# A change to a kernel

A Trainium2 kernel in Tile for eight cores. Each change is traced through the code before it is run; then its result is given, and at the end why.

## The inputs

From the reference program:

~~~python
kernel_name = 'mk_decoder_preln_d1_seqx_r4_251c52'
~~~

The reference program's inputs, by name, type and shape, before any split over the cores:

~~~text
x: bfloat16 [4, 1024, 256]
ctx_1024: bfloat16 [4, 77, 256]
L0_attn_qkv_w: bfloat16 [768, 256]
L0_attn_qkv_b: bfloat16 [768]
L0_attn_proj_w: bfloat16 [256, 256]
L0_attn_proj_b: bfloat16 [256]
L0_xattn_Wk: bfloat16 [256, 256]
L0_xattn_Wv: bfloat16 [256, 256]
L0_xattn_bv: bfloat16 [256]
L0_xattn_Wq: bfloat16 [256, 256]
L0_xattn_bq: bfloat16 [256]
L0_xattn_Wo: bfloat16 [256, 256]
L0_xattn_bo: bfloat16 [256]
L0_ffn_norm_weight: bfloat16 [256]
L0_ffn_router_w: bfloat16 [8, 256]
L0_ffn_router_b: bfloat16 [8]
L0_ffn_fc1_w: bfloat16 [8, 1024, 256]
L0_ffn_fc1_b: bfloat16 [8, 1024]
L0_ffn_fc2_w: bfloat16 [8, 256, 1024]
L0_ffn_fc2_b: bfloat16 [8, 256]
~~~

## The kernel

This version passes the check below. Parts that the changes do not touch are left out, as marked.

~~~python
import numpy as np
import ml_dtypes
import concourse.bass as bass
import concourse.tile as tile
from contextlib import ExitStack
from concourse import mybir
from concourse.libnrt import PhysicalAddress, get_dma_mask_from_physical, logical_to_physical_core_id
F32 = mybir.dt.float32
BF = mybir.dt.bfloat16
FH = mybir.dt.float16
AF = mybir.ActivationFunctionType
OP = mybir.AluOpType
AX = mybir.AxisListType
GROUPS = [list(range(8))]
CAP = 96
SHIFT = 64.0
NIT = 5
T1 = [-32.0, -24.0, -16.0, -12.0, -9.0, -7.0, -6.0, -5.0, -4.25, -3.5, -3.0, -2.5, -2.0, -1.5, -1.0, -0.5]
XW = 266
def input_shard_spec():
    b = ("core_a", "core_b")
    e = ("core_a", "core_b", "hbm")
    return {
        "x": (b, None, None),
        "ctx_1024": (b, None, None),
        "L0_ffn_fc1_w": (e, None, None),
        "L0_ffn_fc2_w": (e, None, None),
    }
def _tables():
# ... lines 30 to 39 left out
    for half in range(2):
        a, b = half * 512 + own, (1 - half) * 512 + oth
        res.append(np.concatenate([np.tile(m[i].T, (8, 1)) for i in (a, b) for m in (cos, sin)], 1))
    return np.ascontiguousarray(np.stack(res).astype(np.float16))
def _u16(a, dt):
    return np.ascontiguousarray(np.asarray(a).astype(dt)).view(np.uint16)
def _body(tc, ins, out, shared, safe, flag):
# ... lines 47 to 50 left out
    NCE, NCL = ce_d.shape[1], cl_d.shape[1]
    with ExitStack() as es:
        cpool = es.enter_context(tc.sbuf_pool(name="consts", bufs=1))
# ... lines 54 to 59 left out
        def bank3(name, shape, dt):
            return pp.tile(shape, dt, name=name, tag="S")
        def bank1(name, shape, dt, tag):
            return pq.tile(shape, dt, name=name, tag=tag)
        cet = cpool.tile([128, NCE], BF, name="cet")
        nc.scalar.dma_start(out=cet[:], in_=ce_d[:, :])
        x_sb = cpool.tile([128, 8, 256], BF, name="x_sb")
        xo = x_d[0, bass.ds(half * 512, 512), :].rearrange("(a S t) d -> S a (t d)", a=16, S=8)
        nc.sync.dma_start(out=x_sb[:, 0:4, :].rearrange("p t d -> p (t d)"), in_=xo)
        wq_sb = cpool.tile([128, 6, 256], BF, name="wq_sb", tag="tH")
        nc.sync.dma_start(out=wq_sb[:], in_=ins["L0_attn_qkv_w"][:, :].rearrange("(i p) d -> p i d", p=128))
        tab = cpool.tile([128, 4, 512], FH, name="tab")
# ... lines 72 to 75 left out
        qkb = cpool.tile([4, 128], BF, name="qkb")
# ... lines 77 to 80 left out
        ME, MO = mem_[:, 0:1], mem_[:, 1:2]
        vrow = cpool.tile([4, 4, 32], BF, name="vrow")
# ... lines 83 to 86 left out
        wp_sb = cpool.tile([128, 2, 256], BF, name="wp_sb")
        nc.sync.dma_start(out=wp_sb[:], in_=ins["L0_attn_proj_w"][:, :].rearrange("(i p) d -> p i d", p=128))
        pb_b = cpool.tile([128, 256], BF, name="pb_b")
        nc.sync.dma_start(out=pb_b[:], in_=ins["L0_attn_proj_b"][:].unsqueeze(0).to_broadcast([128, 256]))
        w1_sb = cpool.tile([128, 8, 256], BF, name="w1_sb", tag="tC")
        nc.sync.dma_start(out=w1_sb[:], in_=ins["L0_ffn_fc1_w"][0, :, :].rearrange("(i p) d -> p i d", p=128))
        w2_sb = cpool.tile([128, 2, 1024], BF, name="w2_sb", tag="tD")
        nc.sync.dma_start(out=w2_sb[:], in_=ins["L0_ffn_fc2_w"][0, :, :].rearrange("(i p) d -> p i d", p=128))
        clt = cpool.tile([128, NCL], BF, name="clt")
# ... lines 96 to 98 left out
        IOTA = clt[:, 384:384 + CAP].bitcast(FH)
        o = 384 + CAP
        MTH, MTHN = clt[:, o:o + 17].bitcast(FH), clt[:, o + 17:o + 34].bitcast(FH)
        clf = clt[:, o + 34:].bitcast(F32)
        THR0, NT = clf[:, 0:1], 51 + 34 * (NIT - 1)
        FIRST = clf[:, 1:52].rearrange("p (v c) -> p v c", c=17)
        NEXT = clf[:, 52:1 + NT].rearrange("p (k v c) -> p k v c", v=2, c=17)
        I_f, SLOT = clf[:, 1 + NT:129 + NT], clf[:, 129 + NT:132 + NT]
        ctx_sb = cpool.tile([77, 256], BF, name="ctx_sb")
        nc.sync.dma_start(out=ctx_sb[:], in_=ins["ctx_1024"][0, :, :])
        xw = {}
        for n in ("Wk", "Wv", "Wq", "Wo"):
            xw[n] = cpool.tile([128, 2, 257], BF, name="x" + n)
            nc.sync.dma_start(out=xw[n][:, :, 0:256], in_=ins["L0_xattn_" + n][:, :].rearrange("(i p) d -> p i d", p=128))
        xrow = cpool.tile([2, 2, 128], BF, name="xrow")
        nc.sync.dma_start(out=xrow[0:1], in_=ins["L0_xattn_bq"][:].unsqueeze(0).rearrange("a (i p) -> a i p", p=128))
        nc.sync.dma_start(out=xrow[1:2], in_=ins["L0_xattn_bv"][:].unsqueeze(0).rearrange("a (i p) -> a i p", p=128))
        bo_row = cpool.tile([1, 256], BF, name="bo_row")
        nc.sync.dma_start(out=bo_row[:], in_=ins["L0_xattn_bo"][:].unsqueeze(0))
        nw_row = cpool.tile([2, 128], BF, name="nw_row")
        nc.sync.dma_start(out=nw_row[:], in_=ins["L0_ffn_norm_weight"][:].rearrange("(i p) -> i p", p=128))
        rw_sb = cpool.tile([8, 256], BF, name="rw_sb")
        nc.sync.dma_start(out=rw_sb[:], in_=ins["L0_ffn_router_w"][:, :])
        nw8 = cpool.tile([8, 256], BF, name="nw8")
        nc.sync.dma_start(out=nw8[:], in_=ins["L0_ffn_norm_weight"][:].unsqueeze(0).to_broadcast([8, 256]))
        rb_b = cpool.tile([128, 8], BF, name="rb_b")
        nc.sync.dma_start(out=rb_b[:], in_=ins["L0_ffn_router_b"][:].unsqueeze(0).to_broadcast([128, 8]))
        b1_sb = cpool.tile([64, 128], BF, name="b1_sb")
        nc.sync.dma_start(out=b1_sb[:], in_=ins["L0_ffn_fc1_b"][:, :].rearrange("e (f p) -> (e f) p", p=128))
        if safe:
            b2_sb = cpool.tile([8, 256], BF, name="b2_sb")
            nc.sync.dma_start(out=b2_sb[:], in_=ins["L0_ffn_fc2_b"][:, :])
        if not safe:
            b2d = cpool.tile([32, 4, 256], BF, name="b2d")
# ... lines 133 to 135 left out
        vaug = cpool.tile([128, 8, 16, 32], BF, name="vaug", tag="tG")
        nc.gpsimd.memset(vaug[:, :, :, 17:32], 0.0)
        nc.gpsimd.memset(vaug[:, :, :, 16:17], 1.0)
        wpad = cpool.tile([128, 2, 4, 4, 32], BF, name="wpad")
        nc.gpsimd.memset(wpad[:], 0.0)
        anorm = []
        for i in range(2):
            a = cpool.tile([128, 8, 32], BF, name=f"an{i}")
            nc.gpsimd.memset(a[:], 0.0)
            anorm.append(a)
        epsb = cpool.tile([128, 2], F32, name="epsb")
# ... lines 147 to 151 left out
        warm = cpool.tile([128, 512], BF, name="warm")
# ... lines 153 to 156 left out
        xh = cpool.tile([128, 8, 256], FH, name="xh", tag="tA")
        xT = [cpool.tile([128, 2, 512], FH, name=f"xT{hb}", tag=f"tB{hb}") for hb in range(2)]
        def ln_stats(src, dst):
            st = wpool.tile([128, 6], F32, name="bnst")
            nc.vector.bn_stats(out=st[:], in_=src)
            nc.vector.bn_aggr(out=dst, in_=st[:])
        def ln1_norm(hb):
            mv = cpool.tile([128, 4, 2], F32, name=f"mv{hb}")
            rs = cpool.tile([128, 4], F32, name=f"rs{hb}")
# ... lines 166 to 170 left out
            if na:
                nm = cpool.tile([128, 4], F32, name=f"nm{hb}")
# ... lines 173 to 180 left out
        WT = cpool.tile([128, 2, 768], BF, name="WT")
        WR = cpool.tile([128, 2, 512], BF, name="WR")
# ... lines 183 to 195 left out
        def side_wt1():
            p = bank1("pwB", [128, 4, 2, 128], BF, "M")
            for i, ci in enumerate((1, 3)):
                for dh in range(2):
                    nc.tensor.transpose(p[:, i, dh, :], wq_sb[:, ci, dh * 128:(dh + 1) * 128], I_bf)
                    nc.tensor.transpose(p[:, 2 + i, dh, :], wq_sb[:, ci, dh * 128:(dh + 1) * 128], P_bf)
            for i, ci in enumerate((1, 3)):
                nc.vector.tensor_copy(WT[:, :, ci * 128:(ci + 1) * 128], p[:, i, :, :])
                nc.vector.tensor_copy(WR[:, :, ci * 128:(ci + 1) * 128], p[:, 2 + i, :, :])
        pb_ = bank1("pbias", [128, 8], F32, "O")
        nc.tensor.matmul(pb_[:, 0:4], lhsT=qkb[:], rhs=I_bf[0:4, 0:4], start=True, stop=True)
        bcol = cpool.tile([128, 8], F32, name="bcol")
        bcb = cpool.tile([128, 4], BF, name="bcb")
# ... lines 209 to 212 left out
        def ln1_t(hb):
            pt = bank3(f"pxt{hb}", [128, 2, 512], FH)
            for i in range(4):
                for dh in range(2):
                    nc.tensor.transpose(pt[:, dh, i * 128:(i + 1) * 128], xh[:, 4 * hb + i, dh * 128:(dh + 1) * 128], I_h)
            nc.scalar.copy(xT[hb][:, 0, :], pt[:, 0, :])
            if hb == 0:
                nc.vector.tensor_copy(xT[hb][:, 1, :], pt[:, 1, :])
            else:
                nc.scalar.copy(xT[hb][:, 1, :], pt[:, 1, :])
        Qm = {}
        KT = {}
        rst = {}
        def rope_a(which, hh, ti, tag="M"):
            col, bi = (0, hh) if which == "q" else (256, 2 + hh)
            c0 = col + 128 * hh
            a = bank1("pa", [128, 512], F32, tag)
            for dh in range(2):
                nc.tensor.matmul(a[:], lhsT=WT[:, dh, c0:c0 + 128], rhs=xT[ti][:, dh, :], start=(dh == 0), stop=(dh == 1))
            t1 = wpool.tile([128, 512], FH, name="t1")
            nc.vector.scalar_tensor_tensor(out=t1[:], in0=a[:], scalar=bcol[:, bi:bi + 1], in1=tab[:, 2 * ti, :], op0=OP.add, op1=OP.mult)
            rst[which, hh, ti] = t1
        def rope_b(which, hh, ti, early=False, tag="M"):
# ... lines 236 to 241 left out
            t2 = wpool.tile([128, 512], FH, name="t2")
            if early:
                rb = wpool.tile([128, 512], FH, name="rb")
# ... lines 245 to 248 left out
            if which == "q":
                qr = wpool.tile([128, 512], FH, name="qr")
                nc.vector.tensor_tensor(out=qr[:], in0=t1[:], in1=t2[:], op=OP.add)
                for par in range(2):
                    q = cpool.tile([128, 512], FH, name=f"q{hh}{par}", tag=f"tQ{hh}{par}")
                    (nc.vector if par == 0 else nc.gpsimd).tensor_scalar(out=q[:], in0=qr[:], scalar1=(ME if par == 0 else MO), scalar2=None, op0=OP.mult)
                    Qm[(hh, par)] = q
            else:
                k = cpool.tile([128, 512], FH, name=f"k{hh}{ti}", tag=f"tK{hh}{ti}")
                nc.vector.tensor_tensor(out=k[:], in0=t1[:], in1=t2[:], op=OP.add)
                KT[(hh, ti)] = k
        def proj_v(kt2, eng, tag="M"):
            pv = bank1("pv", [128, 2, 256], F32, tag)
            for k in range(2):
                kt = kt2 * 2 + k
                for dh in range(2):
                    nc.tensor.matmul(pv[:, k, :], lhsT=xT[kt // 4][:, dh, (kt % 4) * 128:(kt % 4 + 1) * 128], rhs=WT[:, dh, 512:768],
                                     start=(dh == 0), stop=(dh == 1))
            dst, src = vaug[:, kt2 * 2:kt2 * 2 + 2, :, 0:16], pv[:].rearrange("p k (h d) -> p k h d", d=16)
            if eng is nc.scalar:
                nc.scalar.copy(dst, src)
            else:
                nc.vector.tensor_copy(dst, src)
# ... lines 272 to 277 left out
        AT = [[cpool.tile([128, 256], BF, name=f"AT{qc}{qd}") for qd in range(4)] for qc in range(2)]
        rall = [cpool.tile([128, 4, 8], F32, name=f"rall{qc}") for qc in range(2)]
# ... lines 280 to 283 left out
        def emit_s(g):
            s = bank3("s", [128, 3, 2, 256], F32)
            for k in range(2):
                for u, (qc, hh, par, kp, j) in enumerate(groups[g]):
                    kt = 2 * kp + k
                    nc.tensor.matmul(s[:, u, k, :], lhsT=KT[(hh, kt // 4)][32 * j:32 * j + 32, (kt % 4) * 128:(kt % 4 + 1) * 128],
                                     rhs=Qm[(hh, par)][32 * j:32 * j + 32, qc * 256:(qc + 1) * 256], start=True, stop=not safe)
                    if safe:
                        h = 8 * hh + 2 * j + par
                        nc.tensor.matmul(s[:, u, k, :], lhsT=I_bf[32 * j:32 * j + 16, 32 * j + h:32 * j + h + 1].to_broadcast([16, 128]), rhs=negm[32 * j:32 * j + 16, qc * 256:(qc + 1) * 256],
                                         start=False, stop=True)
            stiles[g] = s
        def row_maxima():
            mx = cpool.tile([128, 4, 16], F32, name="rowmax")
# ... lines 298 to 307 left out
            nmx = cpool.tile([128, 4, 4, 32], BF, name="nrowmax")
# ... lines 309 to 313 left out
            res = cpool.tile([128, 512], BF, name="negm")
            nc.vector.tensor_copy(res[:], p[:])
            return res
        def emit_pv(g, e):
            done = []
            for k in range(2):
                for u, (qc, hh, par, kp, j) in enumerate(groups[g]):
# ... lines 321 to 327 left out
                    if kt == 7 and j == 3:
                        done.append((qc, qd))
            for qc, qd in done:
                finish_quad(qc, qd)
        def finish_quad(qc, qd):
            ot = wpool.tile([128, 8, 32], F32, name="ot")
            nc.vector.transpose(ot[:].rearrange("p a b -> p (a b)"), ohalf[0][:, qd % 2, :])
            rr = rall[qc][:, qd, :]
            nc.vector.reciprocal(rr, ot[:, :, 16])
            an = anorm[qd % 2]
            nc.vector.tensor_tensor(out=an[:, :, 0:16], in0=ot[:, :, 0:16], in1=rr.unsqueeze(2).to_broadcast([128, 8, 16]), op=OP.mult)
            nc.vector.transpose(AT[qc][qd][:], an[:].rearrange("p a b -> p (a b)"))
        WPT = cpool.tile([128, 4, 256], BF, name="WPT")
        G = cpool.tile([128, 2, 77], FH, name="G")
        Growb = cpool.tile([128, 77], F32, name="Growb")
        VO = cpool.tile([77, 256], FH, name="VO")
        def side_wp0():
            for f in range(2):
                for qd in range(4):
                    hh, par = qd // 2, qd % 2
                    src = wp_sb[:, f, 128 * hh:128 * hh + 128].rearrange("p (j q d) -> p j q d", q=2, d=16)[:, :, par, :]
                    nc.gpsimd.tensor_copy(wpad[:, f, qd, :, 0:16], src)
        def side_wp1(f):
            p = bank1("pwp", [128, 4, 128], BF, "M")
            for qd in range(4):
                nc.tensor.transpose(p[:, qd, :], wpad[:, f, qd, :, :].rearrange("p a b -> p (a b)"), I_bf)
            nc.vector.tensor_copy(WPT[:, :, f * 128:(f + 1) * 128], p[:])
        xst = {}
        def side_x012():
# ... lines 357 to 363 left out
            cols = cpool.tile([128, 4], BF, name="xcols")
            nc.vector.tensor_copy(cols[:], p[:, 0:4])
            ctxT = cpool.tile([128, 2, 77], BF, name="ctxT")
            nc.vector.tensor_copy(ctxT[:], p[:, 8:164].rearrange("p (a b) -> p a b", a=2)[:, :, 0:77])
            woT = cpool.tile([128, 2, 256], BF, name="woT")
# ... lines 369 to 372 left out
            xst["B"] = cpool.tile([128, 2, 257], FH, name="Bm")
            xst["CT"] = cpool.tile([128, 2, 256], FH, name="CT")
        def side_x3(m):
            p = bank1("px3", [128, 257], F32, "M")
            for e in range(2):
                nc.tensor.matmul(p[:], lhsT=xw["Wk"][:, e, m * 128:(m + 1) * 128], rhs=xw["Wq"][:, e, :], start=(e == 0), stop=(e == 1))
            bm = cpool.tile([128, 1], F32, name=f"bm{m}")
            nc.vector.tensor_reduce(out=bm[:], in_=p[:, 0:256], axis=AX.X, op=OP.add)
            nc.vector.tensor_scalar(out=bm[:], in0=bm[:], scalar1=1.0 / 256.0, scalar2=None, op0=OP.mult)
            nc.vector.tensor_scalar(out=xst["B"][:, m, 0:256], in0=p[:, 0:256], scalar1=bm[:], scalar2=None, op0=OP.subtract)
            nc.vector.tensor_copy(xst["B"][:, m, 256:257], p[:, 256:257])
        def side_x4():
# ... lines 385 to 396 left out
            brow = cpool.tile([1, 256], FH, name="brow")
            nc.vector.tensor_copy(brow[:], p[0:1, 256:512])
            xst["brow"] = brow
        def side_x5():
            p = bank1("px5", [128, 2, 256], F32, "M")
            for m in range(2):
                for e in range(2):
                    nc.tensor.matmul(p[:, m, :], lhsT=xw["Wv"][:, e, m * 128:(m + 1) * 128], rhs=xst["woT"][:, e, :], start=(e == 0), stop=(e == 1))
            nc.vector.tensor_copy(xst["CT"][:], p[:])
        def side_x7():
            p = bank1("px7", [77, 256], F32, "M")
            for k in range(2):
                nc.tensor.matmul(p[:], lhsT=xst["ctxT"][:, k, :], rhs=xst["CT"][:, k, :], start=(k == 0), stop=False)
            nc.tensor.matmul(p[:], lhsT=ONE_h[0:1, 0:77], rhs=xst["brow"][:], start=False, stop=True)
            nc.vector.tensor_copy(VO[:], p[:])
        mine1 = cpool.tile([128, 2, 1024], BF, name="mine1", tag="tE")
        mine2 = cpool.tile([128, 8, 256], BF, name="mine2", tag="tF")
        w1all = cpool.tile([128, 8, 2048], BF, name="w1all")
        w2all = cpool.tile([128, 8, 2048], BF, name="w2all")
        def side_w1(q4):
            p = bank1("pw1", [128, 4, 128], BF, "M")
            dh, fq = q4 // 2, q4 % 2
            for f in range(4):
                nc.tensor.transpose(p[:, f, :], w1_sb[:, fq * 4 + f, dh * 128:(dh + 1) * 128], I_bf)
            nc.vector.tensor_copy(mine1[:, dh, fq * 512:(fq + 1) * 512], p[:])
        def side_w2(q4):
            p = bank1("pw2", [128, 2, 256], BF, "M")
            for k in range(2):
                f = q4 * 2 + k
                for h in range(2):
                    nc.tensor.transpose(p[:, k, h * 128:(h + 1) * 128], w2_sb[:, h, f * 128:(f + 1) * 128], I_bf)
            nc.vector.tensor_copy(mine2[:, q4 * 2:q4 * 2 + 2, :], p[:])
        def exchange(dst, src, **pat):
            with tc.collective(replica_groups=GROUPS, shared_outs=[dst], sems=1) as cc:
                (recv,) = cc.sems
                inc = cc.remote_dma_broadcast_einops(dst, src, remote_sem=recv, **pat)
                cc.wait_inc(recv, inc, acquire=[dst])
        nwc = cpool.tile([128, 2], F32, name="nwc")
        rwT = cpool.tile([128, 2, 8], FH, name="rwT")
        b1T = cpool.tile([128, 64], F32, name="b1T")
        def side_cols0():
            rw32 = cpool.tile([8, 256], F32, name="rw32")
            rwm = cpool.tile([8, 1], F32, name="rwm")
            nc.vector.tensor_tensor(out=rw32[:], in0=rw_sb[:], in1=nw8[:], op=OP.mult)
            nc.vector.tensor_reduce(out=rwm[:], in_=rw32[:], axis=AX.X, op=OP.add)
            nc.vector.tensor_scalar(out=rwm[:], in0=rwm[:], scalar1=1.0 / 256.0, scalar2=None, op0=OP.mult)
            rwc = cpool.tile([8, 256], FH, name="rwc")
            nc.vector.tensor_scalar(out=rwc[:], in0=rw32[:], scalar1=rwm[:], scalar2=None, op0=OP.subtract)
            xst["rwc"] = rwc
        def side_cols():
            p = bank1("pc", [128, 96], BF, "M")
            pf = p[:].bitcast(FH)
            nc.tensor.transpose(p[:, 0:2], nw_row[:], I_bf[0:2, 0:2])
            for i in range(2):
                nc.tensor.transpose(pf[:, 8 + 8 * i:16 + 8 * i], xst["rwc"][:, i * 128:(i + 1) * 128], I_h[0:8, 0:8])
            nc.tensor.transpose(p[:, 32:96], b1_sb[:], I_bf[0:64, 0:64])
            nc.vector.tensor_copy(nwc[:], p[:, 0:2])
            nc.vector.tensor_copy(rwT[:], pf[:, 8:24].rearrange("p (a b) -> p a b", b=8))
            nc.vector.tensor_copy(b1T[:], p[:, 32:96])
        xb = cpool.tile([128, 2, 256], F32, name="xb", tag="tI")
        def side_vb0():
            p = bank1("pvb", [128, 4], BF, "M")
            nc.tensor.transpose(p[:], vrow[:].rearrange("p a b -> p (a b)"), I_bf[0:4, 0:4])
            vcol = cpool.tile([128, 4], BF, name="vcol")
            nc.vector.tensor_copy(vcol[:], p[:])
            xst["vcol"] = vcol
        def side_vb1():
            p = bank1("pvb2", [128, 256], F32, "M")
            for qd in range(4):
                nc.tensor.matmul(p[:], lhsT=xst["vcol"][:, qd:qd + 1].to_broadcast([128, 128]), rhs=WPT[:, qd, :], start=(qd == 0), stop=(qd == 3))
            pbe = cpool.tile([128, 256], F32, name="pbe")
            nc.vector.tensor_tensor(out=pbe[:], in0=p[:], in1=pb_b[:], op=OP.add)
            for i in range(2):
                nc.gpsimd.tensor_tensor(out=xb[:, i, :], in0=x_sb[:, i, :], in1=pbe[:], op=OP.add)
            xb16 = cpool.tile([128, 2, 256], FH, name="xb16")
            for i in range(2):
                nc.gpsimd.tensor_tensor(out=xb16[:, i, :], in0=x_sb[:, 2 + i, :], in1=pbe[:], op=OP.add)
            xst["xb16"] = xb16
        x2r = [cpool.tile([128, 2, XW], F32, name=f"x2r{qc}") for qc in range(2)]
        xh3 = [cpool.tile([128, 2, 256], FH, name=f"xh3{qc}") for qc in range(2)]
        vals = cpool.tile([128, 2, 256], F32, name="vals", tag="tB1")
        st = {}
        def t_tiles(qc):
            st["x1", qc] = cpool.tile([128, 2, 256], F32, name=f"x1{qc}", tag=("tC", "tD")[qc])
            st["x1h", qc] = cpool.tile([128, 2, 256], FH, name=f"x1h{qc}", tag=f"u{qc}")
            st["mv2", qc] = cpool.tile([128, 2, 2], F32, name=f"mv2{qc}")
        def t_pmm(qc, k, p):
            for qd in range(4):
                nc.tensor.matmul(p, lhsT=AT[qc][qd][:, k * 128:(k + 1) * 128], rhs=WPT[:, qd, :], start=(qd == 0), stop=(qd == 3))
        def t_x1h(qc, k, p):
            nc.vector.tensor_tensor(out=st["x1h", qc][:, k, :], in0=p, in1=xb[:, 2 * qc + k, :], op=OP.add)
            ln_stats(st["x1h", qc][:, k, :], st["mv2", qc][:, k, :])
        def t_x1(qc, k, p):
            x1 = st["x1", qc]
            nc.vector.tensor_tensor(out=x1[:, k, :], in0=p, in1=xb[:, 2 * qc + k, :], op=OP.add)
        def t_proj0(k):
            if k == 0:
                t_tiles(0)
            p = bank1("pproj", [128, 256], F32, "M")
            t_pmm(0, k, p[:])
            t_x1h(0, k, p[:])
            t_x1(0, k, p[:])
        def t_ln2(qc):
            rs2 = cpool.tile([128, 2], F32, name=f"rs2{qc}")
            nc.scalar.activation(rs2[:], st["mv2", qc][:, :, 1], AF.Ln, bias=EPS1)
            nc.scalar.activation(rs2[:], rs2[:], AF.Exp, scale=-0.5)
            st["rs2", qc] = rs2
        def t_xt2(qc):
            xT2 = cpool.tile([128, 2, 256], FH, name=f"xT2{qc}", tag=f"v{qc}")
            pt = bank1("pxt2", [128, 2, 256], FH, "M")
            for k in range(2):
                for dh in range(2):
                    nc.tensor.transpose(pt[:, dh, k * 128:(k + 1) * 128], st["x1h", qc][:, k, dh * 128:(dh + 1) * 128], I_h)
            if qc == 0:
                nc.vector.tensor_copy(xT2[:], pt[:])
            else:
                nc.scalar.copy(xT2[:, 0, :], pt[:, 0, :])
                nc.vector.tensor_copy(xT2[:, 1, :], pt[:, 1, :])
            st["xT2", qc] = xT2
        def t_sc(qc):
# ... lines 517 to 521 left out
            sb = cpool.tile([128, 2, 77], F32, name=f"sb{qc}")
            for k in range(2):
                nc.vector.scalar_tensor_tensor(out=sb[:, k, :], in0=ps[:, k, 0:77], scalar=st["rs2", qc][:, k:k + 1], in1=Growb[:], op0=OP.mult, op1=OP.add)
            mx = cpool.tile([128, 2], F32, name=f"mx{qc}")
            nc.vector.tensor_reduce(out=mx[:], in_=sb[:], axis=AX.X, op=OP.max)
            nc.vector.tensor_scalar(out=mx[:], in0=mx[:], scalar1=-1.0 / 16.0, scalar2=None, op0=OP.mult)
            es_t = cpool.tile([128, 2, 77], FH, name=f"es{qc}")
            ssum = cpool.tile([128, 2], F32, name=f"ssum{qc}")
            for k in range(2):
                nc.scalar.activation(es_t[:, k, :], sb[:, k, :], AF.Exp, bias=mx[:, k:k + 1], scale=1.0 / 16.0, accum_out=ssum[:, k:k + 1])
            rsum = cpool.tile([128, 2], F32, name=f"rsum{qc}")
            nc.vector.reciprocal(rsum[:], ssum[:])
            st["es", qc], st["rsum", qc] = es_t, rsum
        def t_et(qc):
            pe = bank1("pet", [77, 256], FH, "M")
            for k in range(2):
                nc.tensor.transpose(pe[:, k * 128:(k + 1) * 128], st["es", qc][:, k, :], I_h)
            esT = cpool.tile([77, 256], FH, name=f"esT{qc}")
            nc.vector.tensor_copy(esT[:], pe[:])
            st["esT", qc] = esT
        def t_x2(qc):
            x2 = cpool.tile([128, 2, XW], F32, name=f"x2{qc}", tag=("tA", "tA1")[qc])
            x2h = cpool.tile([128, 2, 256], FH, name=f"x2h{qc}", tag=f"u{qc}")
            p = bank1("px8", [128, 2, 256], F32, "M" if qc == 0 else "O")
            for k in range(2):
                nc.tensor.matmul(p[:, k, :], lhsT=st["esT", qc][:, k * 128:(k + 1) * 128], rhs=VO[:], start=True, stop=True)
            for k in range(2):
                nc.vector.scalar_tensor_tensor(out=x2h[:, k, :], in0=p[:, k, :], scalar=st["rsum", qc][:, k:k + 1],
                                               in1=st["x1", qc][:, k, :], op0=OP.mult, op1=OP.add)
            st["x2", qc], st["x2h", qc], st["px8", qc] = x2, x2h, p
            if qc == 0:
                t_x2f(qc)
        def t_x2f(qc):
            for k in range(2):
                nc.vector.scalar_tensor_tensor(out=st["x2", qc][:, k, 0:256], in0=st["px8", qc][:, k, :], scalar=st["rsum", qc][:, k:k + 1],
                                               in1=st["x1", qc][:, k, :], op0=OP.mult, op1=OP.add)
        def t_ln3(qc):
            x2 = st["x2", qc]
            mv3 = cpool.tile([128, 2, 2], F32, name=f"mv3{qc}")
            rs3 = cpool.tile([128, 2], F32, name=f"rs3{qc}")
            for k in range(2):
                ln_stats(st["x2h", qc][:, k, :], mv3[:, k, :])
            nc.scalar.activation(rs3[:], mv3[:, :, 1], AF.Ln, bias=EPS2, scale=1.0 + 1e-5)
            nc.scalar.activation(rs3[:], rs3[:], AF.Exp, scale=-0.5)
            nc.gpsimd.tensor_copy(x2[:, :, 264:265], mv3[:, :, 0:1])
            nc.gpsimd.tensor_copy(x2[:, :, 265:266], rs3[:].unsqueeze(2))
            st["rs3", qc] = rs3
        def t_xt3(qc):
            pt = bank1("pxt3", [128, 2, 256], FH, "M")
            for k in range(2):
                for dh in range(2):
                    nc.tensor.transpose(pt[:, dh, k * 128:(k + 1) * 128], st["x2h", qc][:, k, dh * 128:(dh + 1) * 128], I_h)
            xT3 = cpool.tile([128, 2, 256], FH, name=f"xT3{qc}", tag=f"v{qc}")
            if qc == 0:
                nc.vector.tensor_copy(xT3[:], pt[:])
            else:
                nc.scalar.copy(xT3[:, 0, :], pt[:, 0, :])
                nc.vector.tensor_copy(xT3[:, 1, :], pt[:, 1, :])
            st["xT3", qc] = xT3
        def t_lg(qc):
# ... lines 582 to 586 left out
            lg = cpool.tile([128, 2, 8], F32, name=f"lg{qc}")
            for k in range(2):
                nc.vector.scalar_tensor_tensor(out=lg[:, k, :], in0=pl[:, k, :], scalar=st["rs3", qc][:, k:k + 1], in1=rb_b[:], op0=OP.mult, op1=OP.add)
            lm = cpool.tile([128, 2], F32, name=f"lm{qc}")
            nc.vector.tensor_reduce(out=lm[:], in_=lg[:], axis=AX.X, op=OP.max)
            nc.vector.tensor_tensor(out=lg[:], in0=lg[:], in1=lm[:].unsqueeze(2).to_broadcast([128, 2, 8]), op=OP.subtract)
            ex = cpool.tile([128, 2, 8], F32, name=f"ex{qc}")
            nc.scalar.activation(ex[:], lg[:], AF.Exp)
            ls = cpool.tile([128, 2], F32, name=f"ls{qc}")
            nc.vector.tensor_reduce(out=ls[:], in_=ex[:], axis=AX.X, op=OP.add)
            nc.scalar.activation(ls[:], ls[:], AF.Ln)
            lrep = cpool.tile([128, 2, 16, 8], F32, name=f"lrep{qc}", tag=("lrep", "tK00")[qc])
            for c in (slice(0, 2),) if qc == 0 else (slice(0, 1), slice(1, 2)):
                n = c.stop - c.start
                lt_ = nc.vector.tensor_tensor(out=lrep[:, c], in0=lg[:, c].unsqueeze(2).to_broadcast([128, n, 16, 8]),
                                              in1=ls[:, c].unsqueeze(2).unsqueeze(3).to_broadcast([128, n, 16, 8]), op=OP.subtract)
            st["done", qc] = lt_
            st["lrep", qc] = lrep
        def t_send(qc):
            lrep = st["lrep", qc]
            lt = cpool.tile([128, 256], F32, name=f"lt{qc}", tag=("lt", "tK01")[qc])
# ... lines 608 to 618 left out
        def t_norm(qc):
            for k in range(2):
                (nc.vector if qc == 0 else nc.gpsimd).tensor_scalar(
                    out=xh3[qc][:, k, :], in0=x2r[qc][:, k, 0:256], scalar1=x2r[qc][:, k, 264:265], scalar2=x2r[qc][:, k, 265:266],
                    op0=OP.subtract, op1=OP.mult)
        ex1 = lambda: exchange(w1all[:], mine1[:].rearrange("p a b -> p (a b)"), repeat="R p f -> S p R f")
        ex2 = lambda: exchange(w2all[:], mine2[:].rearrange("p a b -> p (a b)"), repeat="R p f -> S p R f")
        side = {
            0: [lambda: proj_v(2, nc.vector)], 1: [lambda: proj_v(3, nc.vector)], 2: [side_wt1],
# ... lines 628 to 639 left out
        proj_v(0, nc.scalar, "M")
        if not safe:
            emit_s(0)
        rope_a("k", 0, 1, "O")
        if not safe:
            emit_s(1)
        rope_b("k", 0, 1, False, "M")
        proj_v(1, nc.scalar, "O")
        if safe:
            for g in range(9):
                for f in side.pop(g, []):
# ... lines 651 to 654 left out
        for g in range(len(groups)):
            n = len(groups[g])
            e = epool.tile([128, 3, 2, 256], BF, name="e")
            nc.scalar.activation(e[:, 0:n, :, :], stiles[g][:, 0:n, :, :], AF.Exp, bias=0.0 if safe else -SHIFT, scale=0.25)
            if g < 2:
                emit_pv(g, e)
# ... lines 661 to 664 left out
            for f in side.pop(g, []):
                f()
        assert not side
        pj = bank3("pproj1", [128, 3, 512], F32)
        pj2 = bank3("pproj2", [128, 3, 512], F32)
        def busy(n, dst=pj):
            for _ in range(n if not safe else 0):
                nc.tensor.matmul(dst[:, 2, :], lhsT=warm[:, 0:128], rhs=warm[:], start=True, stop=True)
        def residual(dst, qds, first, last):
            for k in range(2):
                p = dst[:, k, 0:256]
                if first:
                    nc.tensor.matmul(p, lhsT=I_h, rhs=xst["xb16"][:, k, :], start=True, stop=False)
                for qd in qds:
                    nc.tensor.matmul(p, lhsT=AT[1][qd][:, k * 128:(k + 1) * 128], rhs=WPT[:, qd, :], start=False, stop=last and qd == qds[-1])
        x1h = cpool.tile([128, 2, 256], FH, name="x1h1", tag="u1")
        mv2 = cpool.tile([128, 2, 2], F32, name="mv21")
# ... lines 682 to 696 left out
        esn = cpool.tile([128, 2, 77], FH, name="esn")
        for k in range(2):
            nc.vector.tensor_scalar(out=esn[:, k, :], in0=st["es", 1][:, k, :], scalar1=st["rsum", 1][:, k:k + 1], scalar2=None, op0=OP.mult)
        st["es", 1] = esn
        t_et(1)
        busy(1)
        x2 = cpool.tile([128, 2, XW], F32, name="x21", tag="tA1")
        x2h = cpool.tile([128, 2, 256], FH, name="x2h1", tag="u1")
        st["x2", 1], st["x2h", 1] = x2, x2h
        for k in range(2):
            nc.tensor.matmul(pj2[:, k, 0:256], lhsT=st["esT", 1][:, k * 128:(k + 1) * 128], rhs=VO[:], start=False, stop=True)
        busy(1)
        for k in range(2):
            nc.scalar.copy(x2h[:, k, :], pj2[:, k, 0:256])
        t_ln3(1)
        t_xt3(1)
        busy(3)
        t_lg(1)
        busy(3)
        with tc.issue_after(st["done", 1].ins):
            nc.vector.tensor_copy(x2[:, :, 0:256], pj2[:, 0:2, 0:256])
        t_send(1)
        order.close()
        with tc.issue_after(st["done", 1].ins):
            t_norm(0)
        okt = cpool.tile([128, 3, 32], F32, name="okt")
        ok = cpool.tile([128, 1], F32, name="ok")
        okall = cpool.tile([128, 8], F32, name="okall")
        def check_softmax():
            for qc in range(2):
                r = rall[qc][:].rearrange("p a b -> p (a b)")
                nc.gpsimd.tensor_scalar(out=okt[:, 0, :], in0=r, scalar1=1e-35, scalar2=None, op0=OP.is_ge)
                nc.gpsimd.tensor_scalar(out=okt[:, 2, :], in0=r, scalar1=1e30, scalar2=None, op0=OP.is_le)
                nc.gpsimd.tensor_tensor(out=okt[:, 0, :], in0=okt[:, 0, :], in1=okt[:, 2, :], op=OP.mult)
                if qc == 1:
                    nc.gpsimd.tensor_tensor(out=okt[:, 0, :], in0=okt[:, 0, :], in1=okt[:, 1, :], op=OP.mult)
                nc.gpsimd.tensor_scalar(out=okt[:, 2, 0:2], in0=st["mv2", qc][:, :, 1], scalar1=1e30, scalar2=None, op0=OP.is_le)
                nc.gpsimd.tensor_tensor(out=okt[:, 1, :], in0=okt[:, 0, :], in1=okt[:, 2, 0:1].to_broadcast([128, 32]), op=OP.mult)
                nc.gpsimd.tensor_tensor(out=okt[:, 1, :], in0=okt[:, 1, :], in1=okt[:, 2, 1:2].to_broadcast([128, 32]), op=OP.mult)
        def check_slots():
            nc.gpsimd.tensor_scalar(out=okt[:, 2, :], in0=pos1[:].rearrange("p a b -> p (a b)"), scalar1=CAP + 0.5, scalar2=None, op0=OP.is_le)
            nc.gpsimd.tensor_tensor(out=okt[:, 2, :], in0=okt[:, 2, :], in1=okt[:, 1, :], op=OP.mult)
            nc.vector.tensor_reduce(out=ok[:], in_=okt[:, 2, :], axis=AX.X, op=OP.min)
            exchange(okall[:], ok[:], repeat="R p f -> S p (R f)")
        def raise_flag():
            om = cpool.tile([128, 1], BF, name="okmin")
            nc.vector.tensor_reduce(out=om[:], in_=okall[:], axis=AX.X, op=OP.min)
            p = pm("pflag", [1, 1], F32, "A")
            nc.tensor.matmul(p[:], lhsT=om[:], rhs=ONE_bf[:, 0:1], start=True, stop=True)
            nc.vector.tensor_scalar(out=flag[:], in0=p[:], scalar1=127.5, scalar2=None, op0=OP.is_lt)
        if not safe:
            check_softmax()
        ps1.close()
        ps2 = es.enter_context(ExitStack())
        ph_pool = ps2.enter_context(tc.psum_pool(name="ph", bufs=2))
        pm_pool = ps2.enter_context(tc.psum_pool(name="pm", bufs=1))
        if not safe:
            bpool = ps2.enter_context(tc.sbuf_pool(name="rows", bufs=4))
            dpool = ps2.enter_context(tc.tile_pool(name="rowd", bufs=1, space=bass.MemoryType.DRAM))
        def pm(name, shape, dt, tag):
            return pm_pool.tile(shape, dt, name=name, tag=tag)
        def small(name):
            return wpool.tile([128, 1], F32, name=name)
        tall = cpool.tile([128, 8], F32, name="tall")
        junk = cpool.tile([128, 256], BF, name="junk", tag="tK10")
        junka = cpool.tile([128, 256], BF, name="junka", tag="tK11")
        junk17 = cpool.tile([128, 3, 17], F32, name="junk17", tag="v1")
        rt = cpool.tile([128, NIT - 1, 2, 17], F32, name="rt", tag="v0")
        w = cpool.tile([128, 1], F32, name="w")
        tmine = cpool.tile([128, 1], F32, name="tmine")
        counting = es.enter_context(ExitStack())
        counting.enter_context(nc.allow_low_precision(reason="counts of at most 256 are exact in fp16"))
        thr = THR0
        lim = 511.5 - 8 * 128
        def fill(after, n, c=512):
            with tc.issue_after(after.ins):
                p = pm("fill", [128, 512], F32, "D")
                for _ in range(n if not safe else 0):
                    nc.tensor.matmul(p[:, 0:c], lhsT=warm[:, 0:128], rhs=warm[:, 0:c], start=True, stop=True)
        def total(dst, pc, tab_, v=0):
            nc.vector.scalar_tensor_tensor(out=junk17[:, v, :], in0=pc[:], scalar=lim, in1=tab_, op0=OP.is_ge, op1=OP.mult, accum_out=dst)
        def advance(k, pc):
            lo = small("lo")
            if k == 0:
                total(w[:], pc, FIRST[:, 1, :], 2)
                total(lo[:], pc, FIRST[:, 2, :], 1)
                for c in (slice(0, 1), slice(1, NIT - 1)):
                    nc.gpsimd.tensor_scalar(out=rt[:, c], in0=NEXT[:, c], scalar1=w[:], scalar2=None, op0=OP.mult)
            else:
                total(lo[:], pc, rt[:, k - 1, 1, :], 1)
            return lo
        for k in range(NIT):
            cnt = wpool.tile([128, 2], FH, name="cnt")
            with tc.issue_after(st["done", 1].ins) if k == 0 else ExitStack():
                nc.vector.tensor_scalar(out=junk[:], in0=vals[:, 0, :], scalar1=thr, scalar2=None, op0=OP.is_ge, op1=OP.add, accum_out=cnt[:, 0:1])
            nc.scalar.activation(junka[:], vals[:, 1, :], AF.Sign, bias=thr, scale=-1.0, accum_out=cnt[:, 1:2])
            if k:
                nc.vector.tensor_scalar(out=rt[:, k - 1, :, 16], in0=rt[:, k - 1, :, 16], scalar1=lo[:], scalar2=None, op0=OP.add)
            pc = pm("pcnt", [128, 17], F32, "AB"[k % 2])
            nc.tensor.matmul(pc[:], lhsT=cnt[:, 0:1].to_broadcast([128, 128]), rhs=MTH, start=True, stop=False)
            last = nc.tensor.matmul(pc[:], lhsT=cnt[:, 1:2].to_broadcast([128, 128]), rhs=MTHN, start=False, stop=True)
            if k < NIT - 1:
                if k and not safe:
                    fill(last, 2, 480)
                th = small("th")
# ... lines 802 to 807 left out
        counting.close()
        exchange(tall[:], tmine[:], repeat="R p f -> S p (R f)")
        if not safe:
            fill(last, 4)
        M = cpool.tile([128, 4, 8], BF, name="M")
        prob = cpool.tile([128, 4, 8], F32, name="prob")
        for qc in range(2):
            nc.scalar.activation(prob[:, 2 * qc:2 * qc + 2, :], x2r[qc][:, :, 256:264], AF.Exp)
        gdum = cpool.tile([128, 1], F32, name="gdum")
# ... lines 817 to 821 left out
        for t in range(4):
            nc.tensor.matmul(ppos[:, t, :], lhsT=U_bf, rhs=M[:, t, :], start=True, stop=(t == 0))
            for k in range(t):
                last = nc.tensor.matmul(ppos[:, t, :], lhsT=ONE_bf, rhs=M[:, k, :], start=False, stop=(k == t - 1))
        if not safe:
            fill(last, 2)
        pos1 = cpool.tile([128, 4, 8], F32, name="pos1")
        nc.vector.scalar_tensor_tensor(out=pos1[:], in0=ppos[:], scalar=1.0, in1=M[:], op0=OP.add, op1=OP.mult)
        sel = cpool.tile([128, 4, 8, CAP], FH, name="sel", tag="tI")
        selT = cpool.tile([128, 6, 4, 128], FH, name="selT", tag="tG")
        PIECES = [(7 * i + (1 - 2 * i) * e, sl, 5 * i + (1 - 2 * i) * c, p, n) for i in range(2) for e, sl, c, p, n in
                  ((0, 0, 0, 0, 96), (1, 64, 0, 96, 32), (1, 0, 1, 0, 64), (2, 0, 1, 64, 64), (2, 64, 2, 0, 32), (3, 64, 2, 32, 32), (3, 0, 2, 64, 64))]
        xeT = [cpool.tile([128, 2, 2 * CAP], FH, name=f"xeT{q}", tag=f"tQ{q // 2}{q % 2}") for q in range(4)]
        pw16 = cpool.tile([128, 8, 2, 4], FH, name="pw16")
        def one_hots(e):
            for t in range(4):
                nc.vector.tensor_scalar(out=sel[:, t, e, :], in0=IOTA, scalar1=pos1[:, t, e:e + 1], scalar2=None, op0=OP.is_equal)
        def gather1(e):
            pg = ph_pool.tile([128, 2, 512], F32, name="ph") if e == 0 else pm("pg", [128, 2, 256], F32, "D")
            for dh in range(2):
                for t in range(4):
                    nc.tensor.matmul(pg[:, dh, 0:CAP], lhsT=xh3[t // 2][:, t % 2, dh * 128:(dh + 1) * 128], rhs=sel[:, t, e, :], start=(t == 0), stop=(t == 3))
            nc.scalar.activation(xeT[e // 2][:, 0, (e % 2) * CAP:(e % 2 + 1) * CAP], pg[:, 0, 0:CAP], AF.Copy, scale=nwc[:, 0:1])
            if e == 0:
                nc.scalar.activation(xeT[0][:, 1, 0:CAP], pg[:, 1, 0:CAP], AF.Copy, scale=nwc[:, 1:2])
            else:
                nc.vector.tensor_scalar(out=xeT[0][:, 1, CAP:2 * CAP], in0=pg[:, 1, 0:CAP], scalar1=nwc[:, 1:2], scalar2=None, op0=OP.mult)
        def gather(q):
            pg = pm("pg", [128, 2, 256], F32, "A")
            for dh in range(2):
                for t in range(4):
                    nc.tensor.matmul(pg[:, dh, 0:2 * CAP], lhsT=xh3[t // 2][:, t % 2, dh * 128:(dh + 1) * 128],
                                     rhs=sel[:, t, 2 * q:2 * q + 2, :].rearrange("p a b -> p (a b)"), start=(t == 0), stop=(t == 3))
            for dh in range(2):
                nc.scalar.activation(xeT[q][:, dh, :], pg[:, dh, 0:2 * CAP], AF.Copy, scale=nwc[:, dh:dh + 1])
        if not safe:
            one_hots(0)
            gather1(0)
            nc.gpsimd.tensor_copy(pw16[:, :, 0, :].rearrange("p e t -> p t e"), pos1[:])
        gm = cpool.tile([128, 4, 8], F32, name="gm")
        nc.gpsimd.tensor_tensor(out=gm[:], in0=prob[:], in1=M[:], op=OP.mult)
        gs = cpool.tile([128, 4], F32, name="gs")
# ... lines 864 to 867 left out
        def load_rows(c):
            bcast[c] = bpool.tile([128, 2, 4, 128], FH, name="bcast")
            for e in range(8):
                span = [(p, p + n) for e_, sl, c_, p, n in PIECES if (e_, c_) == (e, c)]
                if span:
                    lo, hi = min(span)[0], max(span)[1]
                    nc.sync.dma_start(out=bcast[c][lo:hi].rearrange("p b c d -> p (b c d)"),
                                      in_=rows[8 * e:8 * e + 8, :].rearrange("a b -> (a b)").unsqueeze(0).to_broadcast([hi - lo, 1024]))
        if safe:
            wgt = cpool.tile([128, 4, 8], F32, name="wgt")
# ... lines 878 to 881 left out
            wgtT = cpool.tile([8, 4, 128], BF, name="wgtT")
            nc.vector.tensor_copy(wgtT[:], pwt[:])
        else:
            wgt = cpool.tile([128, 4, 8], FH, name="wgt")
# ... lines 886 to 890 left out
            pwT = cpool.tile([64, 2, 128], FH, name="pwT")
            nc.scalar.copy(pwT[:, 0, :], pw[0:64, 0, :])
            nc.scalar.copy(pwT[0:32, 1, :], pw[0:32, 1, :])
            rows = dpool.tile([64, 128], FH, name="rows")
# ... lines 895 to 900 left out
        Y = cpool.tile([128, 6, 256], FH, name="Y", tag="tA")
        def ffn_h(e):
            ph = ph_pool.tile([128, 2, 512], F32, name="ph")
            for f in range(8):
                for dh in range(2):
                    nc.tensor.matmul(ph[:, f // 4, (f % 4) * CAP:(f % 4 + 1) * CAP], lhsT=w1all[:, e, dh * 1024 + f * 128:dh * 1024 + (f + 1) * 128],
                                     rhs=xeT[e // 2][:, dh, (e % 2) * CAP:(e % 2 + 1) * CAP], start=(dh == 0), stop=(dh == 1))
            hb = wpool.tile([128, 8, CAP], BF, name="hb")
            nc.vector.tensor_tensor(out=hb[:].rearrange("p (a b) c -> p a b c", a=2), in0=ph[:, :, 0:4 * CAP].rearrange("p a (b c) -> p a b c", c=CAP),
                                    in1=b1T[:, e * 8:e * 8 + 8].rearrange("p (a b) -> p a b", a=2).unsqueeze(3).to_broadcast([128, 2, 4, CAP]), op=OP.add)
            H = wpool.tile([128, 8, CAP], BF, name="H", bufs=3)
            nc.scalar.activation(H[:], hb[:], AF.Gelu)
            return H
        def ffn_y(e, H):
            py = pm("py", [CAP, 256], F32, "A" if e > 2 and e % 2 else "D")
            for f in range(8):
                nc.tensor.matmul(py[:], lhsT=H[:, f, :], rhs=w2all[:, e, f * 256:(f + 1) * 256], start=(f == 0), stop=(f == 7))
            for i, (e_, sl, c, p, n) in enumerate(PIECES):
                if e_ == e:
                    if e == 5:
                        nc.vector.tensor_copy(Y[p:p + n, c, :], py[sl:sl + n, :])
                    else:
                        nc.scalar.copy(Y[p:p + n, c, :], py[sl:sl + n, :])
        def sel_t(c):
            nc.vector.scalar_tensor_tensor(out=selT[:, c, :, :], in0=bcast[c][:, 0], scalar=SLOT[:, min(c, 5 - c):min(c, 5 - c) + 1], in1=bcast[c][:, 1], op0=OP.is_equal, op1=OP.mult)
            if c < 2:
                load_rows(c + 4)
        def combine(c):
            for t in range(4):
                nc.tensor.matmul(accs[t // 2][:, t % 2, :], lhsT=selT[:, c, t, :], rhs=Y[:, c, :], start=False, stop=(c == 5 and t % 2 == 1))
        def slot_experts():
            H = {}
            for e in range(10):
# ... lines 934 to 944 left out
                    for i in range(2):
                        accs[i] = pm(f"acc{i}", [128, 2, 256], F32, "BC"[i])
                        nc.tensor.matmul(accs[i][:].rearrange("p a b -> p (a b)"), lhsT=pwT[0:32, 1, :],
                                         rhs=b2d[:, 2 * i:2 * i + 2, :].rearrange("p a b -> p (a b)"), start=True, stop=False)
                if e == 3:
                    raise_flag()
                if 2 <= e < 8:
                    sel_t(e - 2)
                c = {4: 0, 5: 1, 6: 2, 8: 3, 9: 4}.get(e)
                if e >= 2:
                    ffn_y(e - 2, H[e - 2])
                if c is not None:
                    combine(c)
            combine(5)
        res = cpool.tile([128, 4, 256], F32, name="res", tag="tI") if safe else None
        def dense_experts():
            xnT = cpool.tile([128, 2, 512], FH, name="xnT", tag="tH")
            for t in range(4):
                p = pm("pxn", [128, 2, 128], FH, "A")
                for dh in range(2):
                    nc.tensor.transpose(p[:, dh, :], xh3[t // 2][:, t % 2, dh * 128:(dh + 1) * 128], I_h)
                for dh in range(2):
                    nc.scalar.activation(xnT[:, dh, t * 128:(t + 1) * 128], p[:, dh, :], AF.Copy, scale=nwc[:, dh:dh + 1])
            for t in range(4):
                p = pm("pb2", [128, 256], F32, "D")
                nc.tensor.matmul(p[:], lhsT=wgtT[:, t, :], rhs=b2_sb[:], start=True, stop=True)
                nc.vector.tensor_copy(res[:, t, :], p[:])
            for e in range(8):
                H = cpool.tile([128, 8, 512], BF, name="Hd", tag="tG")
                for f in range(8):
                    ph = ph_pool.tile([128, 512], F32, name="phd", tag="ph")
                    for dh in range(2):
                        nc.tensor.matmul(ph[:], lhsT=w1all[:, e, dh * 1024 + f * 128:dh * 1024 + (f + 1) * 128], rhs=xnT[:, dh, :],
                                         start=(dh == 0), stop=(dh == 1))
                    nc.scalar.activation(H[:, f, :], ph[:], AF.Gelu, bias=b1T[:, e * 8 + f:e * 8 + f + 1])
                for t in range(4):
                    p = pm("pyd", [128, 256], F32, "D")
                    for f in range(8):
                        nc.tensor.matmul(p[:], lhsT=H[:, f, t * 128:(t + 1) * 128], rhs=w2all[:, e, f * 256:(f + 1) * 256], start=(f == 0), stop=(f == 7))
                    nc.vector.scalar_tensor_tensor(out=res[:, t, :], in0=p[:], scalar=wgt[:, t, e:e + 1], in1=res[:, t, :], op0=OP.mult, op1=OP.add)
        if safe:
            dense_experts()
        else:
            slot_experts()
        fin = cpool.tile([128, 4, 256], BF, name="fin", tag="tC")
        allf = [cpool.tile([128, 8, 256], BF, name=f"allf{t}", tag=("tI", "tH", "tE", "tF")[t]) for t in range(4)]
        ov = out.rearrange("b s d -> (b s) d").rearrange("(p S t) d -> p S t d", S=8, t=4)
        for t in range(4):
            nc.vector.tensor_tensor(out=fin[:, t, :], in0=res[:, t, :] if safe else accs[t // 2][:, t % 2, :], in1=x2r[t // 2][:, t % 2, 0:256], op=OP.add)
        with tc.collective(replica_groups=GROUPS, shared_outs=[a[:] for a in allf], sems=4 if safe else 8) as cc:
            if safe:
                for t in range(4):
                    inc = cc.remote_dma_broadcast_einops(allf[t][:], fin[:, t, :], remote_sem=cc.sems[t], repeat="R p f -> S p R f")
                    cc.wait_inc(cc.sems[t], inc, acquire=[allf[t][:]])
                for t in range(4):
                    nc.sync.dma_start(out=ov[:, :, t, :], in_=allf[t][:])
            else:
                parts = [(t, h, h + 64) for t in range(4) for h in (0, 64)]
                for arm in tc.SwitchCoreId([mybir.EngineType.Pool, mybir.EngineType.SP], n=128):
                    rank = arm.logical % 8
                    home = arm.logical - rank
                    dst = PhysicalAddress.from_phys(logical_to_physical_core_id(home))
                    if rank:
                        mask = get_dma_mask_from_physical(arm.pa.phys, dst.phys)
                        for i, (t, lo, hi) in enumerate(parts):
                            cc.remote_dma(allf[t][lo:hi, rank, :], fin[lo:hi, t, :], remote_sem=cc.sems[i], pid=dst.pnc, routing_id=dst.rid, dma_engine_mask=mask)
                    else:
                        cc.wait_entry_barrier(synchronizes=[a[:] for a in allf])
                        src = [logical_to_physical_core_id(home + k) for k in range(1, 8)]
                        inc = sum(get_dma_mask_from_physical(k, dst.phys).bit_count() for k in src)
                        for pr in range(2):
                            nc.sync.dma_start(out=ov[:, 0, 2 * pr:2 * pr + 2, :], in_=fin[:, 2 * pr:2 * pr + 2, :])
                        for i, (t, lo, hi) in enumerate(parts):
                            cc.wait_inc(cc.sems[i], inc, acquire=[allf[t][lo:hi]])
                            nc.sync.dma_start(out=ov[lo:hi, 1:8, t, :], in_=allf[t][lo:hi, 1:8, :])
def kernel(tc: tile.TileContext, ins: dict, outs: list) -> None:
    nc = tc.nc
    bf = ml_dtypes.bfloat16
    idx = np.arange(128)
    perm = np.zeros((128, 128))
    perm[idx ^ 1, idx] = 1.0
    me = ((idx // 16) % 2 == 0).astype(np.float32)[:, None]
    ce = np.concatenate([_u16(np.eye(128), bf), _u16(perm, bf), _u16(np.eye(128), np.float16),
                         _u16(me, np.float32), _u16(1 - me, np.float32)], 1)
    ce_d = nc.inline_tensor(ce.view(bf), name="const_early")
    t1 = np.array(T1)
    wid = np.append(t1[1:], 0.0) - t1
    thr0 = t1[idx // 8][:, None]
    d_lo = np.append(0.0, t1[1:] - t1[:-1])
    d_w = np.append(0.0, wid[1:] - wid[:-1])
    offs = np.stack([(idx // 8) * 16.0 ** -k for k in range(1, NIT)], 1)
    ck = np.stack([-16.0 ** -k + (offs[:, k] if k < NIT - 1 else 0.0 * idx) for k in range(1, NIT)], 1)
    t_w, t_lo = np.append(d_w, wid[0])[None, :], np.append(d_lo, t1[0])[None, :]
    first = [t_lo + offs[:, 0:1] * t_w, t_w + 0.0 * idx[:, None], t_lo + 0.0 * idx[:, None]]
    later = []
    for k in range(1, NIT):
        step = np.full((128, 16), 16.0 ** -k)
        later += [step, ck[:, k - 1:k], step, np.full((128, 1), -16.0 ** -k)]
    strow = np.concatenate(first + later, 1)
    mth = (idx[:, None] // 8 == np.arange(17)[None, :]).astype(np.float32)
    cl = np.concatenate([
        _u16(np.ones((128, 128)), bf), _u16(idx[:, None] < idx[None, :], bf), _u16(np.ones((128, 128)), np.float16),
        _u16(np.tile(np.arange(1, CAP + 1)[None, :], (128, 1)), np.float16),
        _u16(mth, np.float16), _u16(-0.5 * mth, np.float16),
        _u16(thr0, np.float32), _u16(strow, np.float32), _u16(np.eye(128), np.float32),
        _u16(np.stack([np.where(idx < 96, idx, idx - 32), idx % 64, np.where(idx < 64, 64 + idx % 32, idx - 64)], 1) + 1.0, np.float32)], 1)
    cl_d = nc.inline_tensor(cl.view(bf), name="const_late")
    tab_d = nc.inline_tensor(_tables(), name="rope_tab")
    pid = nc.sync.partition_id()
    shared = {"half": pid % 2, "ce": ce_d, "cl": cl_d, "tab": tab_d}
    with tc.sbuf_pool(name="flag", bufs=1) as fpool:
        flag = fpool.tile([1, 1], mybir.dt.int32, name="flag")
        _body(tc, ins, outs[0], shared, False, flag)
        redo = nc.values_load(flag[0:1, 0:1], min_val=0, max_val=1)
        with tc.If(redo > 0):
            _body(tc, ins, outs[0], shared, True, None)
~~~

## The check

Each version is built for the chip and then run in the instruction-level simulator with its race detector on. The run must end, and the outputs must be finite and agree with the reference within bounds. A version can fail by a data race, a semaphore race, a deadlock, NaN or inf, wrong values, a read of memory that it has not written, or a refusal by the build. The simulator fills memory that was never written with NaN and refuses most reads of bytes that still belong to an earlier tile. Tile gives a tile its slot at its first write; tiles of one tag take their slots in the order in which the code first writes them, while other ready work may be reordered; a deadlock over slots is found when the kernel is built.

## Change 1, to the kernel above

~~~diff
--- before.py
+++ after.py
@@ -743,7 +743,7 @@
             nc.vector.tensor_reduce(out=om[:], in_=okall[:], axis=AX.X, op=OP.min)
             p = pm("pflag", [1, 1], F32, "A")
             nc.tensor.matmul(p[:], lhsT=om[:], rhs=ONE_bf[:, 0:1], start=True, stop=True)
-            nc.vector.tensor_scalar(out=flag[:], in0=p[:], scalar1=127.5, scalar2=None, op0=OP.is_lt)
+            nc.vector.tensor_scalar(out=flag[:], in0=p[:], scalar1=128.5, scalar2=None, op0=OP.is_lt)
         if not safe:
             check_softmax()
         ps1.close()
@@ -991,7 +991,9 @@
         ov = out.rearrange("b s d -> (b s) d").rearrange("(p S t) d -> p S t d", S=8, t=4)
         for t in range(4):
             nc.vector.tensor_tensor(out=fin[:, t, :], in0=res[:, t, :] if safe else accs[t // 2][:, t % 2, :], in1=x2r[t // 2][:, t % 2, 0:256], op=OP.add)
-        with tc.collective(replica_groups=GROUPS, shared_outs=[a[:] for a in allf], sems=4 if safe else 8) as cc:
+        if not safe:
+            done = cpool.tile([128, 8], F32, name="done")
+        with tc.collective(replica_groups=GROUPS, shared_outs=[a[:] for a in allf] + ([] if safe else [done[:]]), sems=4 if safe else 9) as cc:
             if safe:
                 for t in range(4):
                     inc = cc.remote_dma_broadcast_einops(allf[t][:], fin[:, t, :], remote_sem=cc.sems[t], repeat="R p f -> S p R f")
@@ -1017,6 +1019,8 @@
                         for i, (t, lo, hi) in enumerate(parts):
                             cc.wait_inc(cc.sems[i], inc, acquire=[allf[t][lo:hi]])
                             nc.sync.dma_start(out=ov[lo:hi, 1:8, t, :], in_=allf[t][lo:hi, 1:8, :])
+                inc = cc.remote_dma_broadcast_einops(done[:], ok[:], remote_sem=cc.sems[8], repeat="R p f -> S p (R f)")
+                cc.wait_inc(cc.sems[8], inc, acquire=[done[:]])
 def kernel(tc: tile.TileContext, ins: dict, outs: list) -> None:
     nc = tc.nc
     bf = ml_dtypes.bfloat16
~~~

### Trace

1. The hunks in order.
 - `raise_flag`: the scalar in `flag = (p < scalar)` goes from 127.5 to 128.5. It touches `flag`, an int32 [1,1], and PSUM tag "A".
 - Tail of `_body`: the fast body gets a `done` tile, [128, 8] F32, in `cpool` with bufs=1 and its own tag.
 - `tc.collective`: `done[:]` joins `shared_outs`, and the fast count of `sems` goes from 8 to 9.
 - After the `SwitchCoreId` loop, in the `else` arm only: a broadcast of `ok` into `done` on `cc.sems[8]`, then `wait_inc`.

2. The flag by numbers. `om` is the minimum of `okall` per partition, and `okall` is a product of comparisons, so each entry is 0 or 1. The matmul against `ONE_bf[:, 0:1]` sums 128 partitions, so a good run gives p = 128. Before, 128 < 127.5 was 0. Now 128 < 128.5 is 1, and any smaller sum gives 1 as well. `redo` is therefore 1 on every core, and `with tc.If(redo > 0)` is always taken.

3. Can cores disagree and leave a collective half entered? No sum up to 128 can yield 0, so all eight enter the second body. `min_val=0, max_val=1` holds too.

4. Does the second body give the right result? It was built before as well, so its slots are already part of the passing build. In `dense_experts`, `res` is first written by `tensor_copy(res[:, t, :], p[:])` and then accumulated for e = 0 to 7. `H` is rewritten under "tG" once per expert, 8·512·2 = 8192 bytes. `ph` is [128,512] F32, one bank, and both start flags follow `dh == 0`. `pyd` closes its group at f = 7 before the `scalar_tensor_tensor` reads it. The arithmetic is dense routing, without the CAP limit.

5. Tags at the safe tail. `res` and `allf[0]` share "tI". The loop over t reads `res[:, t, :]` into `fin` before any shared output is written, so the order is res, fin, allf[0]. "tH" goes from `xnT` to `allf[1]`, after the last expert. These close in code order.

6. Which safe lines cannot be checked? `row_maxima`, `emit_pv`, `t_sc`, `t_lg` and `t_send` are partly left out. The printed guards agree: `fill` and `busy` issue zero matmuls, `bias=0.0 if safe else -SHIFT` matches the extra `negm` matmul, and that matmul closes with `start=False, stop=True`.

7. Output writes. In the fast body only the home core stores `ov`; in the safe body all cores store their own `ov`. On the home core the second stores overwrite the first, through the same `out` handle that Tile follows. The last value is the dense one.

8. `done` and `ok`. `ok` is F32 [128,1], written by the `tensor_reduce` in `check_slots`; that function already broadcasts it with the same pattern "R p f -> S p (R f)" into the same shape as `okall`. Shapes and dtype therefore match, and growth is 32 bytes per partition. Nothing computes with `done`, so its only readers are the remote writes and the acquire. The name `done` in `emit_pv` is a local list, and `st["done", qc]` is a key; neither collides.

9. Semaphores. `parts` has 4·2 = 8 entries, i = 0 to 7, so index 8 is only the new broadcast's. `inc` is recomputed after the arms, so home's mask sum is not reused. Every core sends to all and waits for all, which makes a symmetric exchange with no cyclic wait: home first needs sems 0 to 7, which ranks 1 to 7 send before reaching the broadcast.

10. Is the entry barrier covered for `done`? Home calls `wait_entry_barrier(synchronizes=[a[:] for a in allf])`, a list without `done`. Could home write a peer's `done` bytes too early? `done` has its own tag with one slot, so no earlier tile of that tag lives there. Home also reaches its broadcast after data from all seven peers, each of which passed its own entry barrier. How the builder joins a barrier waited inside arms with a send outside them is not printed, and the Trainium skill does not say.

11. Reuse after the fast body. The safe body can place tiles over `done` and `allf`. Each core's `wait_inc(cc.sems[8], ...)` stands before the second body, so `done` has landed. The home core has acquired all eight parts of `allf`, and it is the only core receiving into `allf`.

12. Weighing. The threshold forces the second body, which is a complete computation of the same output. The riskiest new access is the remote write into `done` behind a home barrier that names only `allf`; the private slot and the sems[8] wait close what the code shows. The forecast is a pass, with a race around the mixed collective as the main alternative.

Verdict before the run: it passes the check (chance of passing: 62 in 100).

### Result

The version passed the check.

## Why change 1 passed

A near version failed with a semaphore race:

~~~text
concourse.bass_interp.WorkerRaceCondition: Worker process crashed during simulation: 2 (exit code 1), 3 (exit code 1), 5 (exit code 1), 6 (exit code 1), 7 (exit code 1)
Worker 2 raised bass_rust.SemaphoreRace: core 6 (I-4503) increments semaphore 255:monotonic_255 from 146 to 148 and is ordered neither after Pool's earlier waits for it nor after every update those waits counted: on hardware it may be what one of them saw instead.
(The other workers' errors are in this exception's `raised`, and on stderr.)
~~~

From that version to this one:

~~~diff
--- before.py
+++ after.py
@@ -992,5 +992,7 @@
         for t in range(4):
             nc.vector.tensor_tensor(out=fin[:, t, :], in0=res[:, t, :] if safe else accs[t // 2][:, t % 2, :], in1=x2r[t // 2][:, t % 2, 0:256], op=OP.add)
-        with tc.collective(replica_groups=GROUPS, shared_outs=[a[:] for a in allf], sems=4 if safe else 8) as cc:
+        if not safe:
+            done = cpool.tile([128, 8], F32, name="done")
+        with tc.collective(replica_groups=GROUPS, shared_outs=[a[:] for a in allf] + ([] if safe else [done[:]]), sems=4 if safe else 9) as cc:
             if safe:
                 for t in range(4):
@@ -1018,4 +1020,6 @@
                             cc.wait_inc(cc.sems[i], inc, acquire=[allf[t][lo:hi]])
                             nc.sync.dma_start(out=ov[lo:hi, 1:8, t, :], in_=allf[t][lo:hi, 1:8, :])
+                inc = cc.remote_dma_broadcast_einops(done[:], ok[:], remote_sem=cc.sems[8], repeat="R p f -> S p (R f)")
+                cc.wait_inc(cc.sems[8], inc, acquire=[done[:]])
 def kernel(tc: tile.TileContext, ins: dict, outs: list) -> None:
     nc = tc.nc
~~~

The easy place to break was the handoff to the second body. `scalar1=128.5` makes 128 < 128.5 true, so every core runs `_body(..., True, None)`, whose exchanges follow the fast body's last collective.

In the near version that collective is one-way: ranks 1 to 7 only call `cc.remote_dma(...)` towards `home`, and no printed line sends data back to them. A fast rank could start the next collectives while a peer's Pool had not finished earlier waits. The message shows this: core 6 raises `monotonic_255` from 146 to 148, ordered neither after Pool's earlier waits nor after every update they counted. The message states that rule. It gives the instruction only as I-4503, without its line. The kernel with `127.5` passes and differs from the near version in that constant alone, so the race comes with the second body; a step of 2 fits one sender of a push broadcast, likely in one of its collectives.

The added lines send `ok` from every core to every core's `done`, counted on `cc.sems[8]`. `cc.wait_inc(..., acquire=[done[:]])` executes nothing itself; later accesses of `done` wait, likely the second body's reuse of those bytes. That ties each core's later accesses of those bytes, and what depends on them, to all eight senders.

The unchanged kernel was protected by `127.5`: in a good run `redo` is 0 and no collective follows. The pass settles nothing about the chip (not run).

The trace in hindsight. The forecast was right, but the trace treated the new broadcast as a risk and missed that it is the fence for the second body's semaphores. Step 9 came nearest, with "Every core sends to all".

Loose: step 9, every core "waits for all": the `wait_inc` on `cc.sems[8]` makes no core wait by itself. False: step 9, home "first needs sems 0 to 7", and step 10, "Home also reaches its broadcast after data from all seven peers": those `wait_inc` lines hold accesses of `allf`, and the broadcast touches `ok` and `done`. Step 11, "so `done` has landed": the call executes nothing itself. Step 8, "its only readers are the remote writes and the acquire": remote writes read `ok`; no printed line reads `done`.

The result settles step 10's barrier doubt for the simulator only. Step 6 rested on left-out lines.

To carry over. When a change lets another round of collectives follow a one-way send to a single core, check what orders each sender's next increments after every peer's earlier waits or after the increments those waits counted, and remember that a plain `wait_inc`, as here, executes nothing itself.
